# A change to a kernel

A Trainium2 kernel in raw Bass. Each change is traced through the code before it is run; then its result is given, and at the end why.

## The inputs

The reference program's inputs, by name, type and shape:

~~~text
x: float32 [8, 128, 144]
cond_1152: float32 [8, 144]
L0_cond_P: float32 [144, 64]
L0_cond_W: float32 [2016, 144]
L0_cond_b: float32 [2016]
L1_cond_W_qkv: float32 [144, 432]
L1_cond_b_qkv: float32 [432]
L1_cond_W_proj: float32 [144, 144]
L1_cond_b_proj: float32 [144]
L1_cond_W_fc1: float32 [144, 576]
L1_cond_b_fc1: float32 [576]
L1_cond_W_fc2: float32 [576, 144]
L1_cond_b_fc2: float32 [144]
L1_cond_W_ada: float32 [144, 864]
L1_cond_b_ada: float32 [864]
L2_cond_ln1_w: float32 [144]
L2_cond_ln1_b: float32 [144]
L2_cond_wq: float32 [144, 144]
L2_cond_wk: float32 [144, 144]
L2_cond_wv: float32 [144, 144]
L2_cond_wo: float32 [144, 144]
L2_cond_wo_b: float32 [144]
L2_cond_ln2_w: float32 [144]
L2_cond_ln2_b: float32 [144]
L2_cond_fc1_w: float32 [144, 576]
L2_cond_fc1_b: float32 [576]
L2_cond_fc2_w: float32 [576, 144]
L2_cond_fc2_b: float32 [144]
L2_cond_ada_w: float32 [144, 864]
L2_cond_ada_b: float32 [864]
L3_cond_g1: float32 [1]
L3_cond_g2: float32 [1]
L3_cond_qkv_w: float32 [432, 144]
L3_cond_qkv_b: float32 [432]
L3_cond_qg: float32 [1]
L3_cond_kg: float32 [1]
L3_cond_proj_w: float32 [144, 144]
L3_cond_proj_b: float32 [144]
L3_cond_fc1_w: float32 [576, 144]
L3_cond_fc1_b: float32 [576]
L3_cond_fc2_w: float32 [144, 576]
L3_cond_fc2_b: float32 [144]
L3_cond_ada_w: float32 [864, 144]
L3_cond_ada_b: float32 [864]
~~~

## The kernel

This version passes the check below. Parts that the changes do not touch are left out, as marked.

~~~python
from contextlib import ExitStack
import numpy as np
import concourse.bass as bass
from concourse import mybir
F32 = mybir.dt.float32
BF16 = mybir.dt.bfloat16
U32 = mybir.dt.uint32
I32 = mybir.dt.int32
ALU = mybir.AluOpType
ACT = mybir.ActivationFunctionType
AX_X = mybir.AxisListType.X
B, T, C = 8, 128, 144
D = 64
CT = C - 128
KT = CT + 1
# ... lines 16 to 21 stand in the diff
Q1, Q2, Q3 = slice(1, 6, 2), slice(0, 3, 2), slice(4, 5)
# ... lines 23 to 29 stand in the diff
LN_EPS = [1e-6, 1e-5, 0.0]
RSQRT_SEED = 1597463007.0
# ... lines 32 to 36 left out
VISITS = LAYERS * B
# ... lines 38 to 52 left out
def program(nc, t, out, spread_mods):
    ctx = ExitStack()
    with ctx:
        def sb(name, shape, dt=F32):
            return ctx.enter_context(nc.sbuf_tensor(name, shape, dt))
        def sem(name):
            return ctx.enter_context(nc.semaphore(name))
        x = sb("x", [T, B, C])
        x_t, x_u = sb("x_t", [128, B * T]), sb("x_u", [CT, B * T])
        c_t, c_u = sb("c_t", [128, B]), sb("c_u", [KT, B])
        e_t, e_u = sb("e_t", [128, B]), sb("e_u", [KT, B])
        s_t, s_u = sb("s_t", [128, B]), sb("s_u", [KT, B])
        p_t, p_u, pT = sb("p_t", [128, D]), sb("p_u", [CT, D]), sb("pT", [D, C])
        skw_t, skw_r = sb("skw_t", [128, D * D]), sb("skw_r", [128, D * D])
# ... lines 67 to 76 stand in the diff
        adaw_u = [sb(f"adaw_u{l}", [KT, 6 * C]) for l in range(LAYERS)]
        aff_t = sb("aff_t", [128, 6])
        aff_u = sb("aff_u", [B, 2, 3, CT])
        qkg = sb("qkg", [T, 2])
        ident = sb("ident", [128, 128])
# ... lines 82 to 87 left out
        half, nhalf = sb("half", [32, 1]), sb("nhalf", [T, 2])
# ... lines 89 to 112 left out
        brief = sb("brief", [128, 6, B * D])
# ... lines 114 to 116 left out
        ef = [brief[0:D, 4:6, :].rearrange("p f (b d) -> p f b d", b=B), sb("ef1", [D, 2, B, D])[:]]
        mod_t = sb("mod_t", [128, LAYERS, 4, B])
        mod_w = sb("mod_w", [128, B])
# ... lines 120 to 126 stand in the diff
        vare, rstd = sb("vare", [T, 2, 2]), sb("rstd", [T, 2, 2])
        msq = sb("msq", [T, 2, 2])
# ... lines 129 to 131 left out
        mT_t, mT_u = sb("mT_t", [128, 2, T]), sb("mT_u", [KS, 2, T], BF16)
        tail = [[sb(f"tail{k}{h}", [T, CT]) for h in range(2)] for k in range(2)]
        tailp = [[sb(f"tailp{k}{h}", [T, SLOTS, KT], BF16) for h in range(2)] for k in range(2)]
        qk = [sb(f"qk{h}", [T, 2, H, HD]) for h in range(2)]
        sq = sb("sq", [T, 2 * H, HD])
        ssq, hy, ny, my = sb("ssq", [T, 2, H]), sb("hy", [T, 2, H]), sb("ny", [T, 2, H]), sb("my", [T, 2, H])
        res = [sb(f"res{h}", [T, 2, H, HD]) for h in range(2)]
# ... lines 139 to 145 left out
        v_aug = [tile.rearrange("p (h r) -> p h r", h=H)
                 for tile in (brief[:, 4, :], brief[:, 5, :], sb("v_aug2", [T, H * 32])[:])]
        nmax = sb("nmax", [T, 2, H])
# ... lines 149 to 157 stand in the diff
        ps = ctx.enter_context(nc.psum_tensor("ps", [128, 8, 512], F32))
        ld = {n: sem("ld_" + n) for n in ("cond", "p", "skw", "x", "misc", "ada0", "ada1", "ada2",
# ... lines 160 to 162 left out
        pool_step = sem("pool_step")
        dve_step = sem("dve_step")
        early_consts = sem("early_consts")
# ... lines 166 to 177 left out
        tail_cast, tail_left, tailw_ready = sem("tail_cast"), sem("tail_left"), sem("tailw_ready")
        act_step = sem("act_step")
        tailp_ready, tail2p_ready = sem("tailp_ready"), sem("tail2p_ready")
        table_used = sem("table_used")
        var1, rstd1 = sem("var1"), sem("rstd1")
        var2, rstd2 = sem("var2"), sem("rstd2")
        ln_ready, ln2_ready = sem("ln_ready"), sem("ln2_ready")
        hT_full, hT_ready = sem("hT_full"), sem("hT_ready")
# ... lines 186 to 191 stand in the diff
        s_full, max_ready = sem("s_full"), sem("max_ready")
        nmp_ready, mT_full, nmT_ready = sem("nmp_ready"), sem("mT_full"), sem("nmT_ready")
        sT_full, prob_ready, prob_used = sem("sT_full"), sem("prob_ready"), sem("prob_used")
        o_raw_ready, back_full, o_n_ready = sem("o_raw_ready"), sem("back_full"), sem("o_n_ready")
        oT_full, oT_ready = sem("oT_full"), sem("oT_ready")
        proj_full, att_ready, att_added = sem("proj_full"), sem("att_ready"), sem("att_added")
        fc1_full, hid_ready = sem("fc1_full"), sem("hid_ready")
        fc2_full, mlp_ready, mlp_added = sem("fc2_full"), sem("mlp_ready"), sem("mlp_added")
# ... lines 200 to 210 left out
        def _(sp):
            def load(dst, src, s):
                sp.dma_start(dst, src).then_inc(ld[s], 16)
# ... lines 214 to 231 left out
            load(aff_u[:], t["aff_u"], "misc")
            load(qkg[:], t["qkg"], "misc")
# ... lines 234 to 240 stand in the diff
            sp.wait_ge(gmod_ready, LAYERS)
            sp.dma_start(spread_mods, gmod_b[:]).then_inc(gmod_stored, 16)
            sp.wait_ge(gmod_stored, 16)
            for l in range(LAYERS):
                if l == 1:
# ... lines 246 to 252 stand in the diff
        def mlp_step(slot, lag):
            m = (slot - lag) // 2
            return m if slot >= lag and (slot - lag) % 2 == 0 and m < STEPS else None
# ... lines 256 to 258 left out
        def _(pool):
            g = nc.gpsimd
            n = [0]
            def step(ins):
                n[0] += 1
                ins.then_inc(pool_step, 1)
                pool.wait_ge(pool_step, n[0])
# ... lines 266 to 315 left out
            for h in range(2):
                for k in range(2):
# ... lines 318 to 324 stand in the diff
                for k in range(2):
                    mul, add = mod_t[:, l, 2 * k + 1, :], mod_t[:, l, 2 * k, :]
# ... lines 327 to 339 left out
            def tail_parts(kind, v, input_ready, used, done):
# ... lines 341 to 352 left out
                step(g.tensor_tensor(y[:], y[:], m[:, 0:CT], ALU.add))
                step(g.tensor_copy(p[:, Q1, 0:CT], again(Q1)))
# ... lines 355 to 378 stand in the diff
            loaded(act, "cond")
            a.activation(e_t[:], c_t[:], ACT.Exp, scale=-1.0)
            a.activation(e_u[0:CT, :], c_u[0:CT, :], ACT.Exp, scale=-1.0).then_inc(silu_e, 1)
# ... lines 382 to 429 left out
            for l in range(LAYERS):
                act.wait_ge(tail_left, LAYERS + l + 1)
                a.activation(tailw[:, l, :], tails[:, l, :], ACT.Copy).then_inc(tailw_ready, 1)
            act.wait_ge(gram_read, 2)
            a.activation(sel[:], one_h[:].rearrange("p (h o) -> p h o", o=1).broadcast_to([128, H, 128]),
                         ACT.Copy).then_inc(sel_ready, 1)
            def v_out(v):
                act.wait_ge(qkv_full, v + 1)
                if v >= 3:
                    act.wait_ge(prob_used, 4 * (v - 3) + 4)
# ... lines 440 to 450 stand in the diff
                    act.wait_ge(qk_normed, 2 * (v - 2 * B) + k + 1)
                src = qk[h][:, k, :, :] if l == 2 else \
                    ps[:, 1, k * C:(k + 1) * C].rearrange("p (h d) -> p h d", d=HD)
                src = src.rearrange("p h (o d) -> p h o d", o=1).broadcast_to([T, H, 3, HD])
                dst = parts[k][h][:, :, 0:HROWS].rearrange("p h (s d) -> p h s d", d=HD)[:, :, (Q1, K1)[k], :]
                a.activation(dst, src, ACT.Copy).then_inc(first_parts, 1)
            def k_out(v):
                act.wait_ge(kT_full, v + 1)
                if v >= 2:
                    act.wait_ge(sT_full, 4 * (v - 2) + 4)
                for n in (0, 4):
                    a.activation(qkT[1][v % 2][:, n:n + 4, :].rearrange("p k t -> p (k t)"),
                                 ps[:, 7, :].bitcast(BF16)[:, n * T:(n + 4) * T], ACT.Copy).then_inc(kT_ready, 1)
            def exps(v, g):
                act.wait_ge(sT_full, 4 * v + g + 1)
                if v >= 1:
                    act.wait_ge(prob_used, 4 * (v - 1) + g + 1)
                a.activation(prob[g].rearrange("p i t -> p (i t)"), ps[:, 2 + g % 2, :], ACT.Exp,
                             scale=SCALE).then_inc(prob_ready, 1)
# ... lines 470 to 476 left out
            def bring_table(f):
                if tables[0]:
                    act.wait_ge(table_used, tables[0])
                tables[0] += 1
                a.activation(table_out[:], half[:], f).then_inc(table_used, 1)
            def gelu(m, r):
                f = ACT.Gelu if m // (B // 2) == 1 else ACT.Gelu_apprx_tanh
                if m >= 1:
                    act.wait_ge(fc2_full, m)
                act.wait_ge(fc1_full, 3 * m + r + 1)
                rows, n = (128, 2) if r < 2 else (64, 1)
# ... lines 488 to 539 stand in the diff
                return pe.matmul(o, lhsT, rhs, start=start, stop=stop, skip_group_check=True)
# ... lines 541 to 653 left out
            def refill(bk, s_, count):
                pe.wait_ge(*reader[bk])
                reader[bk] = (s_, count)
# ... lines 657 to 663 stand in the diff
                o = refill(0, hT_ready, v + 1)
                pe.wait_ge(ln_ready, v + 1)
                pe.transpose(o[:, 0:T], ln[0][v % 2][:, 0:128], ident[:])
                pe.wait_ge(tailp_ready, v + 1)
                turn_parts(o.bitcast(BF16)[0:KS, 2 * T:3 * T], tailp[0][v % 2]).then_inc(hT_full, 1)
            def h2_turn(m):
                o = refill(0, h2T_ready, 2 * m + 2)
                for h in range(2):
                    pe.wait_ge(ln2_ready, 2 * m + h + 1)
                    pe.transpose(o[:, h * T:(h + 1) * T], ln[1][h][:, 0:128], ident[:])
                for h in range(2):
                    pe.wait_ge(tail2p_ready, 2 * m + h + 1)
                    i = turn_parts(o.bitcast(BF16)[0:KS, (4 + h) * T:(5 + h) * T], tailp[1][h])
                i.then_inc(h2T_full, 1)
            def qkv(v):
# ... lines 679 to 684 stand in the diff
                mm(o[:, 0:3 * C], hT_t[h][:], qkvw_t[l][:], True, False)
                mm(o[:, 0:3 * C], hT_u[h][:], tailw[:, l, 0:3 * C], False, True).then_inc(qkv_full, 1)
            def fc1(m, r):
                l = m // (B // 2)
                o = refill(FC1_BANKS[r], hid_ready, 3 * m + r + 1)
# ... lines 690 to 699 stand in the diff
                if h == 0:
                    refill(5, mlp_ready, m + 1)
                    pe.wait_ge(hid_ready, 3 * m + 3)
                for c in range(FFC):
                    rows = 128 if c < 4 else 65
                    i = mm(ps[:, 5, h * C:(h + 1) * C], hid[0:rows, c, h, :], fc2w[l][0:rows, c, :], c == 0, c == FFC - 1)
                if h == 1:
# ... lines 707 to 713 stand in the diff
                i.then_inc((qT_full, kT_full)[k], 1)
# ... lines 715 to 721 left out
            def scores(v, g):
# ... lines 723 to 731 left out
            def max_turn(v):
                o = refill(7, nmT_ready, v + 1).bitcast(BF16)
                pe.wait_ge(nmp_ready, v + 1)
                pe.transpose(o[:, 0:T], nmp[v % 2][:], identb[:]).then_inc(mT_full, 1)
# ... lines 736 to 747 left out
            def pv(v, g):
                if g == 0:
                    refill(4, o_raw_ready, v + 1)
                    pe.wait_ge(v_ready, v + 1)
                pe.wait_ge(prob_ready, 4 * v + g + 1)
                for n in range(4):
                    i = mm(ps[32 * n:32 * n + 32, 4, g * T:(g + 1) * T], v_aug[v % 3][:, head_of(g, n), :], prob[g][:, n, :])
                i.then_inc(prob_used, 1)
            def o_back(v):
                o = refill(4, o_n_ready, v + 1)
                pe.wait_ge(o_raw_ready, v + 1)
                for g in range(4):
                    i = pe.transpose(o[:, g * T:(g + 1) * T], o_raw[v % 2][:, g, :], ident[:])
                i.then_inc(back_full, 1)
            def o_turn(v):
                o = refill(4, oT_ready, v + 1)
                pe.wait_ge(o_n_ready, v + 1)
                turn(o, o_n[v % 2]).then_inc(oT_full, 1)
            def proj(v):
# ... lines 767 to 774 stand in the diff
            qkv(0)
            h_turn(1)
            for slot in range(VISITS + 4):
# ... lines 778 to 823 stand in the diff
            n = [0]
            def did(ins):
                n[0] += 1
                ins.then_inc(dve_step, 1)
                return n[0]
            def need(count):
                dve.wait_ge(dve_step, count)
# ... lines 831 to 836 left out
            k = did(d.reciprocal(e_u[0:CT, :], e_u[0:CT, :]))
            need(k)
# ... lines 839 to 845 stand in the diff
            dve.wait_ge(early_consts, 2)
            d.tensor_copy(elim[:, :, 0:D], ps[0:32, 7, 0:2 * D].rearrange("p (q d) -> p q d", q=2)).then_inc(gram_read, 1)
# ... lines 848 to 991 left out
            def h_out(v):
                dve.wait_ge(hT_full, v + 1)
                if v >= 2:
                    dve.wait_ge(qkv_full, v - 1)
                modulated(v, 0)
                d.tensor_copy(hT_u[v % 2][:], ps[:, 0, :].bitcast(BF16)[0:KS, 2 * T:3 * T]).then_inc(hT_ready, 1)
            def h2_out(m):
                dve.wait_ge(h2T_full, m + 1)
                if m >= 1:
                    dve.wait_ge(fc1_full, 3 * m)
                d.tensor_copy(mT_u[:].rearrange("p h t -> p (h t)"),
                              ps[:, 0, :].bitcast(BF16)[0:KS, 4 * T:6 * T]).then_inc(h2T_ready, 1)
                modulated(2 * m, 1)
                modulated(2 * m + 1, 1).then_inc(h2T_ready, 1)
# ... lines 1006 to 1077 stand in the diff
                    dve.wait_ge(sT_full, 4 * (v - 2) + 4)
                for n in (0, 4):
                    d.tensor_copy(qkT[0][v % 2][:, n:n + 4, :].rearrange("p k t -> p (k t)"),
                                  ps[:, 6, :].bitcast(BF16)[:, n * T:(n + 4) * T]).then_inc(qT_ready, 1)
            def maxima(v, g):
                dve.wait_ge(s_full, 4 * v + g + 1)
                first = head_of(g, 0)
                d.tensor_reduce(nmax[:, v % 2, first:first + 7:2], ps[:, 6 + g % 2, :].rearrange("p (i t) -> p i t", i=4),
                                AX_X, ALU.max, negate=True).then_inc(max_ready, 1)
# ... lines 1087 to 1095 left out
            def max_out(v):
                dve.wait_ge(mT_full, v + 1)
                if v >= 2:
                    dve.wait_ge(sT_full, 4 * (v - 2) + 4)
                d.tensor_copy(nmT[v % 2][:], ps[:, 7, :].bitcast(BF16)[:, 0:T]).then_inc(nmT_ready, 1)
# ... lines 1101 to 1111 left out
            def gated(v):
                h, l, b = v % 2, v // B, v % B
                dve.wait_ge(proj_full, v + 1)
                if b == 0:
                    loaded(dve, f"gmod{l}")
                if v >= 2:
                    dve.wait_ge(att_added, v - 1)
                d.tensor_tensor(attd[h], ps[:, 4, 0:C], gmod[:, l, b, 0:C], ALU.mult).then_inc(att_ready, 1)
            def mlp_out(m):
# ... lines 1121 to 1135 stand in the diff
                if v >= 2:
                    dve.wait_ge(hT_full, v - 1)
                normalise(0, v, ln_ready)
# ... lines 1139 to 1149 left out
            dve.wait_ge(mods_ready, 1)
            dve.wait_ge(pre_read, pre_reads[-1])
# ... lines 1152 to 1205 stand in the diff
    f = {k: np.asarray(v) for k, v in inputs.items()}
    def rows(w, b=None):
        return np.concatenate([w, np.zeros((1, w.shape[1]), np.float32) if b is None else b[None, :]], axis=0)
# ... lines 1209 to 1213 left out
    order = np.concatenate([np.arange(HD) + HD * head_of(g, i) for g in range(4) for i in range(4)])
    p = f["L0_cond_P"]
# ... lines 1216 to 1221 stand in the diff
        return np.concatenate([p_.reshape(C + 1, -1) for p_ in parts], axis=1)
    qkv = [rows(f["L1_cond_W_qkv"], f["L1_cond_b_qkv"]),
           rows(np.concatenate([f["L2_cond_wq"], f["L2_cond_wk"], f["L2_cond_wv"]], axis=1)),
           rows(f["L3_cond_qkv_w"].T, f["L3_cond_qkv_b"])]
    fc1 = [rows(f["L1_cond_W_fc1"], f["L1_cond_b_fc1"]), rows(f["L2_cond_fc1_w"], f["L2_cond_fc1_b"]),
           rows(f["L3_cond_fc1_w"].T, f["L3_cond_fc1_b"])]
    a = {
# ... lines 1229 to 1236 left out
        "tmask": np.repeat(np.array([[-1, 0], [-1, 0], [0, 0], [0, 0], [0, 0], [-1, -1]], np.float32), KT, axis=0),
        "qkg": np.stack([np.broadcast_to(f["L3_cond_qg"], (T,)), np.broadcast_to(f["L3_cond_kg"], (T,))], axis=1),
# ... lines 1239 to 1251 stand in the diff
    nc = bacc.Bacc("TRN2", target_bir_lowering=False, num_devices=1)
# ... lines 1253 to 1262 left out
~~~

## The check

Each version is built for the chip and then run in the instruction-level simulator with its race detector on. The run must end, and the outputs must be finite and agree with the reference within bounds. A version can fail by a data race, a semaphore race, a deadlock, NaN or inf, wrong values, a read of memory that it has not written, or a refusal by the build. The simulator fills memory that was never written with NaN and refuses most reads of bytes that still belong to an earlier tile.

## Change 1, to the kernel above

~~~diff
--- before.py
+++ after.py
@@ -16,6 +16,7 @@
 H, HD = 16, 9
 FF = 4 * C
 FFC = 5
+FFP = 128 * FFC
 LAYERS = 3
 SLOTS = 6
 HROWS = SLOTS * HD
@@ -23,7 +24,8 @@
 K1, K2, K3 = slice(2, 5), slice(0, 2), slice(5, 6)
 KS = SLOTS * KT
 GM = 2 * C + 4 * CT
-WSPLIT = (3 * C + FF) // 4
+NTAIL = 3 * C + FFP
+WSPLIT = NTAIL // 4
 SCALE = float(HD) ** -0.5
 SQUARINGS = 7
 STEPS = LAYERS * B // 2
@@ -67,10 +69,10 @@
         skw_u = skw_r[0:KT, :]
         qkvw_t = [sb(f"qkvw_t{l}", [128, 3 * C]) for l in range(LAYERS)]
         projw_t = [sb(f"projw_t{l}", [128, C]) for l in range(LAYERS)]
-        projw_u = [sb(f"projw_u{l}", [KT, C]) for l in range(LAYERS)]
-        fc1w_t = [sb(f"fc1w_t{l}", [128, FF]) for l in range(LAYERS)]
-        tails = sb("tails", [KS, LAYERS, 3 * C + FF])
-        tailw = sb("tailw", [KS, LAYERS, 3 * C + FF], BF16)
+        projw_u = [sb(f"projw_u{l}", [128, C]) for l in range(LAYERS)]
+        fc1w_t = [sb(f"fc1w_t{l}", [128, FFP]) for l in range(LAYERS)]
+        tails = sb("tails", [KS, LAYERS, NTAIL])
+        tailw = sb("tailw", [KS, LAYERS, NTAIL], BF16)
         tmask = sb("tmask", [KS, 2])
         fc2w = [sb(f"fc2w{l}", [128, FFC, C]) for l in range(LAYERS)]
         adaw_t = [sb(f"adaw_t{l}", [128, 6 * C]) for l in range(LAYERS)]
@@ -120,7 +122,7 @@
         gmod_b = sb("gmod_b", [B, LAYERS, GM])
         gmod = sb("gmod", [T, LAYERS, B, GM])
         mod_v = sb("mod_v", [B, 2, CT])
-        tprod = gmod[0:KS, 1:3, :, :].rearrange("p l b g -> p (l b g)")[:, 0:LAYERS * (3 * C + FF)].rearrange(
+        tprod = gmod[0:KS, 1:3, :, :].rearrange("p l b g -> p (l b g)")[:, 0:LAYERS * NTAIL].rearrange(
             "p (l n) -> p l n", l=LAYERS)
         st6 = sb("st6", [T, 2, 2, 6])
         st2 = sb("st2", [T, 2, 2, 2])
@@ -149,9 +151,8 @@
         nmp = [sb(f"nmp{h}", [T, 128], BF16) for h in range(2)]
         nmT = [sb(f"nmT{h}", [128, T], BF16) for h in range(2)]
         orec = [sb(f"orec{h}", [T, H]) for h in range(2)]
-        o_n = [sb(f"o_n{h}", [T, C + 1]) for h in range(2)]
-        oT_t = [sb(f"oT_t{h}", [128, T]) for h in range(2)]
-        oT_u = [sb(f"oT_u{h}", [KT, T]) for h in range(2)]
+        o_n = [x_t[:, 256 * h:256 * h + 256] for h in range(2)]
+        oT = [x_t[:, 512 + 256 * h:768 + 256 * h].rearrange("p (k t) -> p k t", k=2) for h in range(2)]
         n_far = 4 * n_qkT + n_hid
         attd = [skw_r[:, n_far + h * C:n_far + (h + 1) * C] for h in range(2)]
         mlpd = skw_r[:, n_far + 2 * C:n_far + 4 * C].rearrange("p (h c) -> p h c", h=2)
@@ -186,6 +187,7 @@
         h2T_full, h2T_ready = sem("h2T_full"), sem("h2T_ready")
         qkv_full, qkv_read = sem("qkv_full"), sem("qkv_read")
         v_ready, squared, qk_normed = sem("v_ready"), sem("squared"), sem("qk_normed")
+        ssq_ready, norm_ready = sem("ssq_ready"), sem("norm_ready")
         first_parts, parts_ready = sem("first_parts"), sem("parts_ready")
         qT_full, qT_ready = sem("qT_full"), sem("qT_ready")
         kT_full, kT_ready = sem("kT_full"), sem("kT_ready")
@@ -234,7 +236,7 @@
             for l in range(LAYERS):
                 load(qkvw_t[l][:], t[f"qkv{l}"][0:128, :], f"blk{l}")
                 load(projw_t[l][:], t[f"proj{l}"][0:128, :], f"blk{l}")
-                load(projw_u[l][:], t[f"proj{l}"][128:C + 1, :], f"blk{l}")
+                load(projw_u[l][:], t[f"proj{l}"][128:256, :], f"blk{l}")
                 load(fc1w_t[l][:], t[f"fc1{l}"][0:128, :], f"blk{l}")
                 load(fc2w[l][:, 0:4, :], t[f"fc2{l}"][0:512, :].rearrange("(c p) n -> p c n", p=128), f"blk{l}")
                 load(fc2w[l][0:65, 4, :], t[f"fc2{l}"][512:FF + 1, :], f"blk{l}")
@@ -246,7 +248,7 @@
                     sp.wait_ge(tail_left, 2 * LAYERS)
                 load(gmod[:, l, :, :], spread_mods[:, l, :].partition_broadcast(T), f"gmod{l}")
             for pair in range(B // 2):
-                sp.wait_ge(mlp_added, 2 * (STEPS - B // 2 + pair) + 2)
+                sp.wait_ge(mlp_added, STEPS - B // 2 + pair + 1)
                 sp.dma_start(out[:, 2 * pair:2 * pair + 2, :], x[:, 2 * pair:2 * pair + 2, :]).then_inc(stored, 16)
             sp.wait_ge(stored, 16 * (B // 2))
         FC1_BANKS = (5, 0, 5)
@@ -318,7 +320,10 @@
                     g.memset(parts[k][h][:, :, HROWS:64], 0.0)
             for h in range(3):
                 g.memset(v_aug[h][:, :, HD:HD + 1], 1.0)
-                i = g.memset(v_aug[h][:, :, HD + 1:32], 0.0)
+                g.memset(v_aug[h][:, :, HD + 1:32], 0.0)
+            for h in range(2):
+                g.memset(o_n[h][:, C:C + 1], 1.0)
+                i = g.memset(o_n[h][:, C + 1:256], 0.0)
             i.then_inc(slots_zeroed, 1)
             loaded(pool, "misc")
             for l in range(LAYERS):
@@ -355,24 +360,73 @@
                 step(g.tensor_tensor(y[:], y[:], p[:, 1, 0:CT], ALU.subtract))
                 step(g.tensor_copy(p[:, Q2, 0:CT], again(Q2)))
                 g.tensor_tensor(p[:, 4, 0:CT], y[:], p[:, 0, 0:CT], ALU.subtract).then_inc(done, 1)
-            for slot in range(-2, VISITS + 3):
-                m = mlp_step(slot, 3)
-                v, u = slot + 2, slot - 2
-                if 0 <= u < VISITS:
-                    pool.wait_ge(att_ready, u + 1)
-                    g.tensor_tensor(x[:, u % B, :], x[:, u % B, :], attd[u % 2], ALU.add).then_inc(att_added, 1)
-                if v < VISITS:
-                    pool.wait_ge(var1, v + 1)
-                    h = v % 2
-                    g.tensor_tensor(rstd[:, 0, h:h + 1], vare[:, 0, h:h + 1], nhalf[:, 0:1], ALU.pow).then_inc(rstd1, 1)
-                if m is not None:
-                    pool.wait_ge(var2, m + 1)
-                    g.tensor_tensor(rstd[:, 1, :], vare[:, 1, :], nhalf[:], ALU.pow).then_inc(rstd2, 1)
-                if v < VISITS:
-                    tail_parts(0, v, (ln_ready, v + 1), (hT_full, v - 1) if v >= 2 else None, tailp_ready)
-                if m is not None:
-                    for n_ in (2 * m, 2 * m + 1):
-                        tail_parts(1, n_, (ln2_ready, n_ + 1), (h2T_full, m) if m >= 1 else None, tail2p_ready)
+            def attention_add(u):
+                pool.wait_ge(att_ready, u + 1)
+                g.tensor_tensor(x[:, u % B, :], x[:, u % B, :], attd[u % 2], ALU.add).then_inc(att_added, 1)
+            def first_deviation(v):
+                pool.wait_ge(var1, v + 1)
+                h = v % 2
+                g.tensor_tensor(rstd[:, 0, h:h + 1], vare[:, 0, h:h + 1], nhalf[:, 0:1], ALU.pow).then_inc(rstd1, 1)
+            def first_tail(v):
+                tail_parts(0, v, (ln_ready, v + 1), (hT_full, v - 1) if v >= 2 else None, tailp_ready)
+            def second_deviation(m):
+                pool.wait_ge(var2, m + 1)
+                g.tensor_tensor(rstd[:, 1, :], vare[:, 1, :], nhalf[:], ALU.pow).then_inc(rstd2, 1)
+            def second_tail(m):
+                for n_ in (2 * m, 2 * m + 1):
+                    tail_parts(1, n_, (ln2_ready, n_ + 1), (h2T_full, m) if m >= 1 else None, tail2p_ready)
+            def mlp_add(m):
+                b = 2 * m % B
+                pool.wait_ge(mlp_ready, m + 1)
+                g.tensor_tensor(x[:, b:b + 2, :], x[:, b:b + 2, :], mlpd, ALU.add).then_inc(mlp_added, 1)
+            def inverse_norms(v):
+                pool.wait_ge(ssq_ready, v - 2 * B + 1)
+                if v > 2 * B:
+                    pool.wait_ge(qk_normed, 2 * (v - 2 * B))
+                step(g.tensor_scalar(ssq[:], ssq[:], 1e-24, None, ALU.max))
+                step(g.tensor_scalar(ny[:].bitcast(I32), ssq[:].bitcast(I32), -0.5, RSQRT_SEED, ALU.mult, ALU.add))
+                step(g.tensor_tensor(my[:], ny[:], ny[:], ALU.mult))
+                step(g.tensor_tensor(my[:], my[:], ssq[:], ALU.mult))
+                step(g.tensor_scalar(hy[:], my[:], -10.0 / 3.0, None, ALU.add))
+                step(g.tensor_tensor(my[:], my[:], hy[:], ALU.mult))
+                step(g.tensor_scalar(my[:], my[:], 5.0, None, ALU.add))
+                step(g.tensor_tensor(ny[:], my[:], ny[:], ALU.mult))
+                step(g.tensor_tensor(my[:], ny[:], ny[:], ALU.mult))
+                for kk in range(2):
+                    i = g.tensor_scalar(hy[:, kk, :], ny[:, kk, :], 3.0 / 8.0 * float(HD) ** 0.5, qkg[:, kk:kk + 1],
+                                        ALU.mult, ALU.mult)
+                step(i)
+                step(g.tensor_tensor(my[:], my[:], ssq[:], ALU.mult))
+                step(g.tensor_scalar(my[:], my[:], -0.5 * (3.0 / 8.0) ** 2, 1.5, ALU.mult, ALU.add))
+                g.tensor_tensor(ny[:], my[:], hy[:], ALU.mult).then_inc(norm_ready, 1)
+            for v in range(2):
+                first_deviation(v)
+                first_tail(v)
+            for slot in range(VISITS + 4):
+                v, u = slot, slot - 2
+                new, third = v < VISITS, v + 1 < VISITS and (v + 1) // B == 2
+                m_norm, m_add = mlp_step(slot, 3), mlp_step(slot, 5)
+                if v + 2 < VISITS:
+                    first_deviation(v + 2)
+                if slot % 2 == 0:
+                    if third:
+                        inverse_norms(v + 1)
+                    if v + 2 < VISITS:
+                        first_tail(v + 2)
+                    if 0 <= u < VISITS:
+                        attention_add(u)
+                else:
+                    if v + 2 < VISITS:
+                        first_tail(v + 2)
+                    if 0 <= u < VISITS:
+                        attention_add(u)
+                    if third:
+                        inverse_norms(v + 1)
+                    if m_norm is not None:
+                        second_deviation(m_norm)
+                        second_tail(m_norm)
+                    if m_add is not None:
+                        mlp_add(m_add)
         @block.scalar
         def _(act):
             a = nc.scalar
@@ -440,11 +494,13 @@
                 a.activation(v_aug[v % 3][:, :, 0:HD], ps[:, 1, 2 * C:3 * C].rearrange("p (h d) -> p h d", d=HD),
                              ACT.Copy).then_inc(v_ready, 1)
             def squares(v):
+                act.wait_ge(qkv_full, v + 1)
                 if v % B >= 1:
                     act.wait_ge(qk_normed, 2 * (v - 2 * B))
                 a.activation(sq[:], ps[:, 1, 0:2 * C].rearrange("p (k d) -> p k d", d=HD), ACT.Square).then_inc(squared, 1)
             def first(v, k):
                 h, l = v % 2, v // B
+                act.wait_ge(qkv_full, v + 1)
                 if v >= 2:
                     act.wait_ge((qT_full, kT_full)[k], v - 1)
                 if l == 2:
@@ -488,52 +544,63 @@
                 a.activation(hid[0:rows, 2 * r:2 * r + n, :, :].rearrange("p c h t -> p (c h t)"),
                              ps[0:rows, FC1_BANKS[r], 0:n * 2 * T], f).then_inc(hid_ready, 1)
             def o_T(v):
-                h = v % 2
                 act.wait_ge(oT_full, v + 1)
                 if v >= 2:
                     act.wait_ge(proj_full, v - 1)
-                a.activation(oT_t[h][:], ps[:, 4, 0:T], ACT.Copy)
-                a.activation(oT_u[h][:], ps[0:KT, 4, T:2 * T], ACT.Copy).then_inc(oT_ready, 1)
+                a.activation(oT[v % 2].rearrange("p k t -> p (k t)"), ps[:, 4, 0:2 * T], ACT.Copy).then_inc(oT_ready, 1)
             act.wait_ge(late_consts, 1)
             act.wait_ge(slots_zeroed, 1)
             v_out(0)
             first(0, 0)
             first(0, 1)
             for slot in range(VISITS + 4):
-                v, w = slot, slot - 1
+                v, w, u = slot, slot - 1, slot - 2
                 new, old = v < VISITS, 0 <= w < VISITS
-                m = mlp_step(slot, 4)
-                coming, third = v + 1 < VISITS, (v + 1) // B == 2
-                if new:
-                    k_out(v)
-                if 0 <= slot - 2 < VISITS:
-                    o_T(slot - 2)
+                coming, third = v + 1 < VISITS, v + 1 < VISITS and (v + 1) // B == 2
+                m_fc1, m_fc2 = mlp_step(slot, 4), mlp_step(slot, 5)
+                if slot % 2 == 0:
+                    if old:
+                        exps(w, 0)
+                        exps(w, 1)
+                    if 0 < v < VISITS:
+                        v_out(v)
+                    if new:
+                        k_out(v)
+                    if third:
+                        squares(v + 1)
+                    if 0 <= u < VISITS:
+                        o_T(u)
+                    if old:
+                        exps(w, 2)
+                        exps(w, 3)
+                    if m_fc1 is not None:
+                        bring_table(ACT.Gelu if m_fc1 // (B // 2) == 1 else ACT.Gelu_apprx_tanh)
+                        gelu(m_fc1, 0)
+                else:
+                    if m_fc2 is not None:
+                        gelu(m_fc2, 1)
+                    if new:
+                        v_out(v)
+                    if m_fc2 is not None:
+                        gelu(m_fc2, 2)
+                    if new:
+                        k_out(v)
+                    if third:
+                        squares(v + 1)
+                    if 0 <= u < VISITS:
+                        o_T(u)
+                    if m_fc2 is not None and m_fc2 < STEPS - 1:
+                        bring_table(ACT.Exp)
+                    if old:
+                        exps(w, 0)
+                        exps(w, 1)
+                        exps(w, 2)
+                        exps(w, 3)
                 if coming:
-                    v_out(v + 1)
-                if coming and third:
-                    squares(v + 1)
-                if old:
-                    exps(w, 0)
-                if coming and not third:
                     first(v + 1, 0)
                     first(v + 1, 1)
                 if old:
-                    exps(w, 1)
-                    exps(w, 2)
-                if coming and third:
-                    first(v + 1, 0)
-                    first(v + 1, 1)
-                if old:
-                    exps(w, 3)
-                if m is not None:
-                    bring_table(ACT.Gelu if m // (B // 2) == 1 else ACT.Gelu_apprx_tanh)
-                if old:
                     o_out(w)
-                if m is not None:
-                    gelu(m, 0)
-                    gelu(m, 1)
-                    gelu(m, 2)
-                    bring_table(ACT.Exp)
         @block.tensor
         def _(pe):
             def mm(o, lhsT, rhs, start=True, stop=True):
@@ -657,7 +724,7 @@
                 return ps[:, bk, :]
             def turn(o, src):
                 pe.transpose(o[:, 0:T], src[:, 0:128], ident[:])
-                return pe.transpose(o[0:KT, T:2 * T], src[:, 128:C + 1], ident[:])
+                return pe.transpose(o[:, T:2 * T], src[:, 128:256], ident[:])
             def turn_parts(o, src):
                 return pe.transpose(o, src[:].rearrange("p s c -> p (s c)"), identb[:])
             def h_turn(v):
@@ -679,6 +746,8 @@
                 h, l = v % 2, v // B
                 o = refill(1, qkv_read, v + 1)
                 pe.wait_ge(hT_ready, v + 1)
+                if v >= 1:
+                    pe.wait_ge(v_ready, v)
                 if v % B < 2:
                     loaded(pe, f"blk{l}")
                     pe.wait_ge(tailw_ready, l + 1)
@@ -690,10 +759,9 @@
                 if r == 0:
                     pe.wait_ge(h2T_ready, 2 * m + 2)
                 for c in range(2 * r, min(2 * r + 2, FFC)):
-                    rows = 128 if c < 4 else 64
-                    oo = o[0:rows, (c % 2) * 2 * T:(c % 2 + 1) * 2 * T]
-                    mm(oo, fc1w_t[l][:, c * 128:c * 128 + rows], mT_t[:].rearrange("p h t -> p (h t)"), True, False)
-                    i = mm(oo, tailw[:, l, 3 * C + c * 128:3 * C + c * 128 + rows], mT_u[:].rearrange("p h t -> p (h t)"), False, True)
+                    oo = o[:, (c % 2) * 2 * T:(c % 2 + 1) * 2 * T]
+                    mm(oo, fc1w_t[l][:, c * 128:c * 128 + 128], mT_t[:].rearrange("p h t -> p (h t)"), True, False)
+                    i = mm(oo, tailw[:, l, 3 * C + c * 128:3 * C + c * 128 + 128], mT_u[:].rearrange("p h t -> p (h t)"), False, True)
                 i.then_inc(fc1_full, 1)
             def fc2(m, h):
                 l = m // (B // 2)
@@ -707,7 +775,7 @@
                     i.then_inc(fc2_full, 1)
             def parts_turn(v, k):
                 o = refill(6 + k, (qT_ready, kT_ready)[k], 2 * v + 2).bitcast(BF16)
-                pe.wait_ge(parts_ready, 2 * v + k + 1)
+                pe.wait_ge(parts_ready, v + 1)
                 for pair in range(H // 2):
                     i = pe.transpose(o[:, pair * T:(pair + 1) * T],
                                      parts[k][v % 2][:, 2 * pair:2 * pair + 2, :].rearrange("p h d -> p (h d)"), identb[:])
@@ -767,8 +835,8 @@
                 h, l = v % 2, v // B
                 o = refill(4, att_ready, v + 1)
                 pe.wait_ge(oT_ready, v + 1)
-                mm(o[:, 0:C], oT_t[h][:], projw_t[l][:], True, False)
-                mm(o[:, 0:C], oT_u[h][:], projw_u[l][:], False, True).then_inc(proj_full, 1)
+                mm(o[:, 0:C], oT[h][:, 0, :], projw_t[l][:], True, False)
+                mm(o[:, 0:C], oT[h][:, 1, :], projw_u[l][:], False, True).then_inc(proj_full, 1)
             pe.wait_ge(late_consts, 1)
             pe.wait_ge(sel_ready, 1)
             h_turn(0)
@@ -778,46 +846,69 @@
                 v, w, u = slot, slot - 1, slot - 2
                 new, old = v < VISITS, 0 <= w < VISITS
                 m_fc1, m_fc2 = mlp_step(slot, 4), mlp_step(slot, 5)
+                if slot % 2 == 0:
+                    if old:
+                        scores_T(w, 0)
+                    if 0 < v < VISITS - 1:
+                        h_turn(v + 1)
+                    if 0 <= u < VISITS:
+                        o_back(u)
+                else:
+                    if 0 <= u < VISITS:
+                        o_back(u)
+                    if m_fc2 is not None:
+                        fc1(m_fc2, 2)
+                    if v + 1 < VISITS:
+                        h_turn(v + 1)
                 if new:
                     parts_turn(v, 0)
                     parts_turn(v, 1)
+                if v + 1 < VISITS:
+                    qkv(v + 1)
                 if 0 <= u < VISITS:
                     o_turn(u)
-                if v + 1 < VISITS:
-                    qkv(v + 1)
-                if m_fc1 is not None:
-                    h2_turn(m_fc1)
-                if old:
-                    scores_T(w, 0)
-                if new:
-                    scores(v, 0)
-                if 0 <= u < VISITS:
-                    proj(u)
-                if m_fc1 is not None:
-                    fc1(m_fc1, 0)
-                if m_fc2 is not None:
-                    fc2(m_fc2, 0)
-                if old:
-                    scores_T(w, 2)
-                    pv(w, 0)
-                    pv(w, 1)
-                if new:
-                    scores(v, 2)
-                if old:
-                    pv(w, 2)
-                    pv(w, 3)
-                if m_fc1 is not None:
-                    fc1(m_fc1, 1)
-                if m_fc2 is not None:
-                    fc2(m_fc2, 1)
-                if old:
-                    o_back(w)
-                if v + 2 < VISITS:
-                    h_turn(v + 2)
-                if new:
-                    max_turn(v)
-                if m_fc1 is not None:
-                    fc1(m_fc1, 2)
+                if slot % 2 == 0:
+                    if m_fc1 is not None:
+                        h2_turn(m_fc1)
+                    if new:
+                        scores(v, 0)
+                    if old:
+                        scores_T(w, 2)
+                    if 0 <= u < VISITS:
+                        proj(u)
+                    if m_fc1 is not None:
+                        fc1(m_fc1, 0)
+                    if new:
+                        scores(v, 2)
+                    if old:
+                        for g in range(4):
+                            pv(w, g)
+                    if m_fc1 is not None:
+                        fc1(m_fc1, 1)
+                    if new:
+                        max_turn(v)
+                else:
+                    if old:
+                        scores_T(w, 0)
+                    if new:
+                        scores(v, 0)
+                    if 0 <= u < VISITS:
+                        proj(u)
+                    if m_fc2 is not None:
+                        fc2(m_fc2, 0)
+                    if new:
+                        scores(v, 2)
+                    if old:
+                        scores_T(w, 2)
+                        pv(w, 0)
+                        pv(w, 1)
+                    if m_fc2 is not None:
+                        fc2(m_fc2, 1)
+                    if new:
+                        max_turn(v)
+                    if old:
+                        pv(w, 2)
+                        pv(w, 3)
         @block.vector
         def _(dve):
             d = nc.vector
@@ -839,7 +930,6 @@
             d.tensor_tensor(s_t[:], c_t[:], e_t[:], ALU.mult)
             d.tensor_tensor(s_u[0:CT, :], c_u[0:CT, :], e_u[0:CT, :], ALU.mult).then_inc(silu_ready, 1)
             for h in range(2):
-                d.memset(o_n[h][:, C:C + 1], 1.0)
                 i = d.memset(nmp[h][:], 0.0)
             i.then_inc(late_consts, 1)
             dve.wait_ge(gram_full, 1)
@@ -1006,72 +1096,35 @@
             def of_slots(k, h, slots):
                 return parts[k][h][:, :, 0:HROWS].rearrange("p h (s d) -> p h s d", d=HD)[:, :, slots, :]
             def norms(v):
-                more = v + 1 < VISITS
-                h = slice((v + 1) % 2, (v + 1) % 2 + 1)
                 dve.wait_ge(squared, v - 2 * B + 1)
-                k = did(d.tensor_reduce(ssq[:].rearrange("p k h -> p (k h)"), sq[:], AX_X, ALU.add))
-                if more:
-                    dve.wait_ge(mlp_added, 2 * ((v + 1 - B) // 2) + 2)
-                    k_stats = did(d.bn_stats(st6[:, 0, (v + 1) % 2, :], x[:, (v + 1) % B, :]))
-                need(k)
-                k = did(d.tensor_scalar(ssq[:], ssq[:], 1e-24, None, ALU.max))
-                if more:
-                    need(k_stats)
-                    k_aggr = did(d.bn_aggr(st2[:, 0, (v + 1) % 2, :], st6[:, 0, (v + 1) % 2, :]))
-                need(k)
-                k = did(d.tensor_scalar(ny[:].bitcast(I32), ssq[:].bitcast(I32), -0.5, RSQRT_SEED, ALU.mult, ALU.add))
-                if more:
-                    need(k_aggr)
-                    k_msq = did(d.scalar_tensor_tensor(out=msq[:, 0, h], in0=st2[:, 0, h, 0], scalar=st2[:, 0, h, 0],
-                                                       in1=st2[:, 0, h, 1], op0=ALU.mult, op1=ALU.add))
-                need(k)
-                k = did(d.tensor_tensor(my[:], ny[:], ny[:], ALU.mult))
-                if more:
-                    need(k_msq)
-                    d.tensor_scalar(vare[:, 0, h], msq[:, 0, h], 1e-24 / C, None, ALU.max).then_inc(var1, 1)
-                need(k)
-                need(did(d.tensor_tensor(my[:], my[:], ssq[:], ALU.mult)))
-                need(did(d.scalar_tensor_tensor(out=my[:], in0=my[:], scalar=-10.0 / 3.0, in1=my[:], op0=ALU.add, op1=ALU.mult)))
-                need(did(d.scalar_tensor_tensor(out=ny[:], in0=my[:], scalar=5.0, in1=ny[:], op0=ALU.add, op1=ALU.mult)))
+                d.tensor_reduce(ssq[:].rearrange("p k h -> p (k h)"), sq[:], AX_X, ALU.add).then_inc(ssq_ready, 1)
             def unit_parts(v):
                 h = v % 2
-                k = did(d.scalar_tensor_tensor(out=my[:], in0=ny[:], scalar=-0.5 * (3.0 / 8.0) ** 2, in1=ny[:],
-                                               op0=ALU.mult, op1=ALU.mult))
-                for kk in range(2):
-                    k2 = did(d.tensor_scalar(hy[:, kk, :], ny[:, kk, :], 3.0 / 8.0 * float(HD) ** 0.5, qkg[:, kk:kk + 1],
-                                             ALU.mult, ALU.mult))
-                need(k)
-                need(did(d.tensor_tensor(my[:], my[:], ssq[:], ALU.mult)))
-                need(k2)
-                need(did(d.scalar_tensor_tensor(out=ny[:], in0=my[:], scalar=1.5, in1=hy[:], op0=ALU.add, op1=ALU.mult)))
+                dve.wait_ge(norm_ready, v - 2 * B + 1)
                 if v - 2 * B >= 2:
                     dve.wait_ge(first_parts, 2 * (v - 2) + 2)
                 for kk in range(2):
                     fac = ny[:, kk, :].rearrange("p (h o) -> p h o", o=1).broadcast_to([T, H, HD])
                     src = ps[:, 1, kk * C:(kk + 1) * C].rearrange("p (h d) -> p h d", d=HD)
                     d.tensor_tensor(qk[h][:, kk, :, :], src, fac, ALU.mult).then_inc(qk_normed, 1)
+            flat_parts = brief[:].rearrange("p a n -> p (a n)").bitcast(BF16)
+            def both(h, slot, more):
+                at, stride = 1024 * h + HD * slot, 2048 + HD * more
+                return flat_parts[:, at:at + 2 * stride].rearrange("p (k n) -> p k n", k=2)[:, :, 0:1024].rearrange(
+                    "p k (h n) -> p k h n", h=H)[:, :, :, 0:HD]
             def split(v):
                 h, l = v % 2, v // B
-                firsts, seconds = (slice(1, 2), slice(2, 3)), (slice(0, 1), slice(0, 1))
-                for k in range(2):
-                    dve.wait_ge(first_parts, 2 * v + (k + 1 if l == 2 else 2))
-                    if l == 2:
-                        dve.wait_ge(qk_normed, 2 * (v - 2 * B) + k + 1)
-                    src = qk[h][:, k, :, :] if l == 2 else \
-                        ps[:, 1, k * C:(k + 1) * C].rearrange("p (h d) -> p h d", d=HD)
-                    i = d.tensor_tensor(res[h][:, k, :, :], src, of_slots(k, h, firsts[k])[:, :, 0, :], ALU.subtract)
-                    if k == 0:
-                        did(i)
-                    else:
-                        i.then_inc(qkv_read, 1)
+                dve.wait_ge(first_parts, 2 * v + 2)
+                if l == 2:
+                    dve.wait_ge(qk_normed, 2 * (v - 2 * B) + 2)
+                src = qk[h][:] if l == 2 else ps[:, 1, 0:2 * C].rearrange("p (k h d) -> p k h d", k=2, d=HD)
+                d.tensor_tensor(res[h][:], src, both(h, 3, 0), ALU.subtract).then_inc(qkv_read, 1)
                 dve.wait_ge(qkv_read, v + 1)
                 for k, slots in ((0, Q2), (1, K2)):
                     src = res[h][:, k, :, :].rearrange("p h (o d) -> p h o d", o=1).broadcast_to([T, H, 2, HD])
                     c = did(d.tensor_copy(of_slots(k, h, slots), src))
                 need(c)
-                for k, slots in ((0, Q3), (1, K3)):
-                    d.tensor_tensor(of_slots(k, h, slots)[:, :, 0, :], res[h][:, k, :, :], of_slots(k, h, seconds[k])[:, :, 0, :],
-                                    ALU.subtract).then_inc(parts_ready, 1)
+                d.tensor_tensor(both(h, 4, 1), res[h][:], both(h, 0, 0), ALU.subtract).then_inc(parts_ready, 1)
             def q_out(v):
                 dve.wait_ge(qT_full, v + 1)
                 if v >= 2:
@@ -1121,15 +1174,12 @@
                 l, b = m // (B // 2), 2 * m % B
                 dve.wait_ge(fc2_full, m + 1)
                 if m >= 1:
-                    dve.wait_ge(mlp_added, 2 * m)
+                    dve.wait_ge(mlp_added, m)
                 d.tensor_tensor(mlpd, ps[:, 5, 0:2 * C].rearrange("p (h c) -> p h c", h=2), gmod[:, l, b:b + 2, C:2 * C],
                                 ALU.mult).then_inc(mlp_ready, 1)
-                dve.wait_ge(mlp_ready, m + 1)
-                for h in range(2):
-                    d.tensor_tensor(x[:, b + h, :], x[:, b + h, :], mlpd[:, h, :], ALU.add).then_inc(mlp_added, 1)
             def next_input(v):
                 if v >= B:
-                    dve.wait_ge(mlp_added, 2 * ((v - B) // 2) + 2)
+                    dve.wait_ge(mlp_added, (v - B) // 2 + 1)
                 variances(0, [v], var1)
             def next_normal(v):
                 dve.wait_ge(rstd1, v + 1)
@@ -1152,54 +1202,84 @@
             h_out(0)
             h_out(1)
             split(0)
-            for slot in range(VISITS + 4):
-                v, w = slot, slot - 1
-                new, old = v < VISITS, 0 <= w < VISITS
-                m_norm, m_fc1, m_out = mlp_step(slot, 3), mlp_step(slot, 4), mlp_step(slot, 5)
-                if new:
-                    q_out(v)
-                if m_fc1 is not None:
-                    h2_out(m_fc1)
-                third = v + 1 < VISITS and (v + 1) // B == 2
-                if third:
-                    maxima(v, 0)
-                    norms(v + 1)
-                elif v + 2 < VISITS:
-                    next_input(v + 2)
-                if 0 <= slot - 2 < VISITS:
-                    gated(slot - 2)
-                if third:
-                    maxima(v, 1)
-                    unit_parts(v + 1)
-                elif new:
-                    maxima(v, 0)
-                if m_norm is not None:
-                    dve.wait_ge(att_added, 2 * m_norm + 2)
-                    variances(1, [2 * m_norm, 2 * m_norm + 1], var2)
-                if new and not third:
-                    maxima(v, 1)
-                if v + 2 < VISITS:
-                    next_normal(v + 2)
-                if v + 1 < VISITS:
-                    split(v + 1)
-                if m_norm is not None:
-                    dve.wait_ge(rstd2, m_norm + 1)
-                    if m_norm >= 1:
-                        dve.wait_ge(h2T_full, m_norm)
-                    for u in (2 * m_norm, 2 * m_norm + 1):
-                        normalise(1, u, ln2_ready)
-                if new:
-                    maxima(v, 2)
-                    maxima(v, 3)
-                    max_parts(v)
-                if v + 2 < VISITS:
-                    h_out(v + 2)
-                if new:
-                    max_out(v)
-                if old:
-                    attended(w)
-                if m_out is not None:
-                    mlp_out(m_out)
+            def second_input(m):
+                dve.wait_ge(att_added, 2 * m + 2)
+                variances(1, [2 * m, 2 * m + 1], var2)
+            def second_normal(m):
+                dve.wait_ge(rstd2, m + 1)
+                if m >= 1:
+                    dve.wait_ge(h2T_full, m)
+                for v in (2 * m, 2 * m + 1):
+                    normalise(1, v, ln2_ready)
+            for slot in range(VISITS + 5):
+                v, u = slot, slot - 2
+                new, third = v < VISITS, v + 1 < VISITS and (v + 1) // B == 2
+                m_norm, m_fc1, m_out = mlp_step(slot, 3), mlp_step(slot, 4), mlp_step(slot, 6)
+                if slot % 2 == 0:
+                    if 0 < v < VISITS - 1:
+                        h_out(v + 1)
+                    if m_out is not None:
+                        mlp_out(m_out)
+                    if 0 <= u < VISITS:
+                        attended(u)
+                    if new:
+                        q_out(v)
+                    if third:
+                        norms(v + 1)
+                    if v + 2 < VISITS:
+                        next_input(v + 2)
+                    if m_fc1 is not None:
+                        h2_out(m_fc1)
+                    if new:
+                        maxima(v, 0)
+                        maxima(v, 1)
+                    if 0 <= u < VISITS:
+                        gated(u)
+                    if v + 2 < VISITS:
+                        next_normal(v + 2)
+                    if new:
+                        maxima(v, 2)
+                    if third:
+                        unit_parts(v + 1)
+                    if new:
+                        maxima(v, 3)
+                        max_parts(v)
+                    if v + 1 < VISITS:
+                        split(v + 1)
+                    if new:
+                        max_out(v)
+                else:
+                    if v + 2 < VISITS:
+                        next_input(v + 2)
+                    if v + 1 < VISITS:
+                        h_out(v + 1)
+                    if 0 <= u < VISITS:
+                        attended(u)
+                    if v + 2 < VISITS:
+                        next_normal(v + 2)
+                    if new:
+                        q_out(v)
+                    if third:
+                        norms(v + 1)
+                    if new:
+                        maxima(v, 0)
+                        maxima(v, 1)
+                    if 0 <= u < VISITS:
+                        gated(u)
+                    if m_norm is not None:
+                        second_input(m_norm)
+                    if new:
+                        maxima(v, 2)
+                        maxima(v, 3)
+                        max_parts(v)
+                    if third:
+                        unit_parts(v + 1)
+                    if m_norm is not None:
+                        second_normal(m_norm)
+                    if new:
+                        max_out(v)
+                    if v + 1 < VISITS:
+                        split(v + 1)
 def kernel(**inputs):
     import concourse.bacc as bacc
     from concourse.bass_utils import run_bass_kernel_spmd
@@ -1216,6 +1296,10 @@
     vec = lambda v: np.broadcast_to(v, (C,))
     aff = np.stack([f["L2_cond_ln1_w"], f["L2_cond_ln1_b"], f["L2_cond_ln2_w"], f["L2_cond_ln2_b"],
                     vec(f["L3_cond_g1"]), vec(f["L3_cond_g2"])], axis=1)
+    def wide(w):
+        return np.concatenate([w, np.zeros((w.shape[0], FFP - FF), np.float32)], axis=1)
+    def tall(w):
+        return np.concatenate([w, np.zeros((256 - w.shape[0], w.shape[1]), np.float32)], axis=0)
     def modulation(w, b):
         w = rows(w, b).reshape(C + 1, 6, C)
         parts = [w[:, [2, 5], :], w[:, [0, 1, 3, 4], 128:C], w[:, [0, 1, 3, 4], 0:128]]
@@ -1239,13 +1323,14 @@
         "ada0": modulation(f["L1_cond_W_ada"], f["L1_cond_b_ada"]),
         "ada1": modulation(f["L2_cond_ada_w"], f["L2_cond_ada_b"]),
         "ada2": modulation(f["L3_cond_ada_w"].T, f["L3_cond_ada_b"]),
-        "proj0": rows(f["L1_cond_W_proj"][order], f["L1_cond_b_proj"]),
-        "proj1": rows(f["L2_cond_wo"][order], f["L2_cond_wo_b"]),
-        "proj2": rows(f["L3_cond_proj_w"].T[order], f["L3_cond_proj_b"]),
+        "proj0": tall(rows(f["L1_cond_W_proj"][order], f["L1_cond_b_proj"])),
+        "proj1": tall(rows(f["L2_cond_wo"][order], f["L2_cond_wo_b"])),
+        "proj2": tall(rows(f["L3_cond_proj_w"].T[order], f["L3_cond_proj_b"])),
         "fc20": rows(f["L1_cond_W_fc2"], f["L1_cond_b_fc2"]),
         "fc21": rows(f["L2_cond_fc2_w"], f["L2_cond_fc2_b"]),
         "fc22": rows(f["L3_cond_fc2_w"].T, f["L3_cond_fc2_b"]),
     }
+    fc1 = [wide(w) for w in fc1]
     for l in range(LAYERS):
         a[f"qkv{l}"], a[f"fc1{l}"] = qkv[l][0:128], fc1[l][0:128]
         a[f"tail{l}"] = np.tile(np.concatenate([qkv[l][128:], fc1[l][128:]], axis=1), (SLOTS, 1))
~~~

### Trace

1. The diff, in order.
 - FFP=640, NTAIL=432+640=1072, WSPLIT=268. `projw_u`, `fc1w_t`, `tails`, `tailw` and `tprod` are widened.
 - `o_n` and `oT` become views of `x_t`. `ssq_ready` and `norm_ready` are new.
 - SP: `projw_u` load rows, `mlp_added` counted per pair.
 - Pool: memsets of `o_n`, RSQRT moved here (`inverse_norms`), `mlp_add` moved here, new slot order.
 - ACT: `v_out(v)` moves into slot v, gelu is split over two slots, `o_T` is one copy.
 - PE: full-width turn, `v_ready` wait in `qkv`, 128-row fc1, `parts_ready` v+1, new order.
 - DVE: `norms` and `unit_parts` shortened, `both` views, new order, 29 slots. Host: `wide`, `tall`.

2. Space and shapes. `o_n`, `oT_t` and `oT_u` free 1160+1024+1024=3208 bytes per partition. Growth is 768+768+384=1920. `tprod` needs 3·1072=3216 of 2·8·352=5632 elements. `tails` matches the host width, since `fc1 = [wide(w) for w in fc1]` precedes the loop. These fit.

3. Projection padding. `o_n` column 144 is 1.0 and 145..255 are 0. The second transpose takes columns 128:256, so the ones land in row 16 of `oT[h][:, 1, :]`. `tall(rows(...))` puts the bias at row 144, row 16 of `projw_u`, with zeros below. The product is unchanged. PE reads Pool's memset after ACT's `act.wait_ge(slots_zeroed, 1)`, through `v_ready` and `pv`, `o_raw_ready`, `o_back`, then `o_n_ready`. Those bytes are written and ordered. Whether every early read of `x_t` precedes the Pool memset lies in left-out lines.

4. `both`. Flat brief has 6144 bf16; the stride 2048 places k one pair of 1024 slabs on. Old first pieces were slots 1 and 2; Q1 is {1,3,5} and K1 is {2,3,4}, so slot 3 holds the first piece for both. Slot 0 is in Q2 and K2. Slot 4 with `more`=1 gives Q3=4 and K3=5. Largest slice end: 1060+2·2057=5174, in range; last element 4085, below the `v_aug` slabs at 4096. `split` waits `first_parts` 2v+2 and `need(c)`, and `parts_turn` waits v+1 of one increment per visit. Counts agree.

5. RSQRT on Pool. hy=my−10/3, my=my·hy, +5, times ny; then ny²·ssq·(−0.5·9/64)+1.5, times the scaled hy. This equals the removed arithmetic. Every dependent step waits through `step`; the kk=0 and kk=1 writes to `hy` touch different slices, `hy[:, kk, :]`, and need no order between them. ssq is rewritten only after `unit_parts` waited `norm_ready`; ny only after `qk_normed` 2(v−16). No PSUM operand reaches Pool. `qkg` is covered by `loaded(pool, "misc")`. The removed statistics in `norms` are taken over by `next_input(v + 2)` in every slot.

6. Does Pool block on `mlp_add`? It sits in slot 2m+5, and `mlp_out(m)` is in DVE slot 2m+6. Take m=0: DVE slot 6 first does `h_out(7)`. That needs `h_turn(7)`, hence `ln_ready` 8 and `tailp_ready` 8: `first_tail(7)` runs in Pool slot 5 before `mlp_add(0)`. `second_tail(1)` is also earlier. Then `mlp_out(0)` waits `fc2_full` 1 from PE slot 5, and `next_input(8)` follows it and waits `mlp_added` 1. No cycle. Last: m=11, Pool slot 27, DVE slot 28 (range 29); stores wait 9..12.

7. Even slot, v=16. PE: `scores_T(15,0)`, `h_turn(17)`, `o_back(14)`, `parts_turn(16)`, `qkv(17)`. The last waits `qkv_read` 17 (previous slot), `hT_ready` 18 (first in DVE slot) and `v_ready` 17; ACT reaches `v_out(16)` after exps(15,0..1), fed by PE's first item. ACT then does `k_out`, `squares(17)`; DVE `norms(17)`; Pool has waited on `var1` for 18, which DVE issues next. `o_T(14)` precedes exps(15,2), feeding `proj(14)` before `fc1(6,0)`; `mlp_out(5)` precedes that on DVE. `unit_parts(17)` precedes `split(17)`, whose firsts come after `gelu(6,0)`. It progresses.

8. Odd slot, v=17. `gelu(6,1)` uses fc1 from slot 16. `fc1(6,2)` waits `hid_ready` 19, from `gelu(6,0)`. `h_turn(18)` waits bank 0's `hid_ready` 20. `second_input(7)` needs `att_added` 16: Pool does `first_tail(19)`, then `attention_add(15)`; DVE has already issued `next_normal(19)` and `gated(15)`. `max_out` precedes `split(18)`, and ACT's firsts follow exps(16,3). No cycle. Slot 0: `v_out(0)` is in the prologue and PE skips `h_turn(1)`; slot 1 turns visit 2. Bank 4 passes `o_raw_ready`, `o_n_ready`, `oT_ready`, `att_ready` in program order.

9. Bank 1: can `qkv(v+1)` overwrite what `v_out(v)` reads? The new `pe.wait_ge(v_ready, v)` inside `qkv(v)` closes that, and `first` and `squares` now wait `qkv_full` themselves.

10. Do ACT and DVE read bank 1 together? For layers 0 and 1, `split(v)` reads `ps[:, 1, 0:2 * C]` after `first_parts`. Formerly `v_out(v+1)` came before `first(v+1)`, so the wait covered it. Now `v_out(v)` comes after `first(v)` and waits only `qkv_full` and `prob_used`. In even slots exps(w,0) waits on `max_out(w)`, which DVE issues before `split(v)`, so no semaphore edge separates the reads. The Trainium skill's PSUM page counts read against read in one bank and quadrant as a collision.
 In layer 2, `qk_normed` orders `unit_parts` before `first`, and `split` reads SBUF.

11. How exposed is step 10? Both accesses are reads, so no value depends on their order. In even slots, two exps of 512 columns stand between `max_out` and `v_out`, while the split's read of 288 columns starts directly after `max_out`. In odd slots after the first, `o_out`, and later `gelu(m,1)`, stand between. In slot 1 `v_out(1)` directly follows `first(1,1)`, while `split(1)` waits behind the maxima of visit 0. Overlap looks unlikely in time; whether the checker reports unordered PSUM reads is not shown.

12. Weighing. Waits, counts, shapes and arithmetic close. The riskiest new write, `qkv` over a late `v_out`, is closed by the `v_ready` wait. The one open fault is the unordered pair of reads in bank 1 (B). Forecast: a pass, with B as the alternative.

Verdict before the run: it passes the check (chance of passing: 57 in 100).

### Result

The version failed with a data race.

~~~text
PsumBankConflict: PSUM bank conflict (core 0): DVE READ(ps) and the earlier Activation READ(ps) both use PSUM bank 1, partitions 0-31, and nothing orders them: the earlier instruction is Activation instruction #60 and engine DVE is only synchronized with Activation instructions through #59.
Prior Instruction I-1558 : ACT Activation wait:S[qkv_full]>=2 out=[dt.float32@brief_set+2560:[[3072, 128], [32, 16], [1, 9]]] in=[dt.float32@ps_set+800:[[4096, 128], [1, 144]], 0, 1, 0] func=ActivationFunctionType.Copy  update:S[v_ready]++1
Current Instruction I-8105 : DVE TensorTensor wait:S[first_parts]>=4 out=[dt.float32@res1_set:[[288, 128], [1, 288]]] in=[dt.float32@ps_set+512:[[4096, 128], [1, 288]], dt.bfloat16@brief_set+1051:[[6144, 128], [2048, 2], [64, 16], [1, 9]]] op=AluOpType.subtract  update:S[qkv_read]++1
~~~

## Trying a fix

Step 10 found it: `split(1)`, waiting `first_parts` 4, and `v_out(1)`, waiting `qkv_full` 2, read bank 1 unordered. A repair needs an edge between them; a `qkv_read` wait in `v_out` suits, since ACT only needs the previous DVE slot. Visit 0 is already ordered by `first_parts`.

~~~diff
--- before.py
+++ after.py
@@ -490,4 +490,6 @@
             def v_out(v):
                 act.wait_ge(qkv_full, v + 1)
+                if v >= 1:
+                    act.wait_ge(qkv_read, v + 1)
                 if v >= 3:
                     act.wait_ge(prob_used, 4 * (v - 3) + 4)
~~~

`split(v)` reads bank 1 and raises `qkv_read` to v+1 in DVE slot v-1, so `v_out(v)` in ACT slot v now follows it. Its `first_parts` come from ACT slot v-1, so no cycle forms; visit 0 skips the wait because `v_out(0)` precedes its firsts. The count has one ordered increment per visit. The remaining risk is another conflict hidden behind the first, such as one that rests on left-out lines. Chance of passing: 80 in 100.

The patched version passed the check.

The run confirms that this edge ends the report and lets the run finish with right values; the patched version was not run on a chip. The patch cures the fault. In layer 2 it adds order that the bank does not need, since `split` reads `qk` there, and gives up that overlap. A wait on `v_ready` v+1 in `split`, for layers 0 and 1 only, is another place, untried.

## Why change 1 failed

Two reads count as a conflict: the Trainium skill's PSUM page measures a ScalarE read against a VectorE read in one bank and quadrant, disjoint columns included, as an error with wrong data if they overlap. Whether these two overlap on a chip was not measured. The old kernel ran `v_out(v + 1)` before `first(v + 1, 0)`, so the `first_parts` wait in `split` covered it.

The trace in hindsight. Step 10 reached the cause, pair and mechanism included. Step 11 then argued it away. Its "no value depends on their order" ignores the PSUM page that step 10 had just cited, where colliding reads mostly return wrong data. Its "Overlap looks unlikely in time" puts timing estimates in place of a semaphore edge, though it names slot 1's `v_out(1)` and `split(1)`, exactly the failing pair. "Whether the checker reports unordered PSUM reads is not shown" gave too little weight to the race detector, with which the check fails a version on a data race. Step 12 therefore weighed a certain missing edge as a mere alternative. Step 9 holds, but covers only the next matmul's write. The sums in steps 2, 4 and 6 recount correctly. The patched version needed no change beyond the edge that step 10 found missing.

To carry over. When a reorder moves a PSUM read behind the instruction whose semaphore another engine's read of the same bank and quadrant waits on, look for another chain of waits between the two reads. If there is none, count it as a bank conflict whatever the estimated timing.
